# Layer weight loading in the local layers: the loader is hoisted, regrouped with Wqkv split in three, and layer 0 is loaded from the setup block

A Trainium2 kernel in raw Bass, reviewed for correctness before it was run.

## The reference

~~~python
import numpy as np
import jax
import jax.numpy as jnp
def _softmax(x, axis=-1):
    return jax.nn.softmax(x, axis=axis)
def _gelu(x):
    return jax.nn.gelu(x, approximate=True)
def _silu(x):
    return jax.nn.silu(x)
def _sigmoid(x):
    return jax.nn.sigmoid(x)
def _layernorm(x, axis=-1, eps=1e-05):
    m = jnp.mean(x, axis=axis, keepdims=True)
    v = jnp.var(x, axis=axis, keepdims=True)
    return (x - m) / jnp.sqrt(v + eps)
def _scatter_add(tgt, idx, src, axis=0):
    return tgt.at[idx].add(src)
def _segment_sum(src, seg, n):
    return jax.ops.segment_sum(src, seg, n)
kernel_name = 'mk_seq_preln_d1_jaxref_r8_71755c'
def setup_inputs(seed: int=0):
    np.random.seed(seed)
    _w = jnp.asarray
    def _L0_attn_setup():
        import jax, jax.numpy as jnp
        import numpy as np
        B, S, D, H = (2, 256, 128, 16)
        HD = D // H
        key = jax.random.key(seed)
        ks = jax.random.split(key, 16)
        sc = 0.02
        return {'hidden_states': jax.random.normal(ks[0], (B, S, D), jnp.float32), 'Wq': jax.random.normal(ks[1], (D, D), jnp.float32) * sc, 'bq': jnp.zeros((D,), jnp.float32), 'Wk': jax.random.normal(ks[2], (D, D), jnp.float32) * sc, 'bk': jnp.zeros((D,), jnp.float32), 'Wv': jax.random.normal(ks[3], (D, D), jnp.float32) * sc, 'bv': jnp.zeros((D,), jnp.float32), 'Wo': jax.random.normal(ks[4], (D, D), jnp.float32) * sc, 'bo': jnp.zeros((D,), jnp.float32), 'rel_W': jax.random.normal(ks[5], (3, 2 * D), jnp.float32) * sc, 'rel_b': jnp.zeros((3,), jnp.float32), 'logical_bias': jax.random.normal(ks[6], (H, 3), jnp.float32) * sc, 'gate_W': jax.random.normal(ks[7], (H, D), jnp.float32) * sc, 'gate_b': jnp.zeros((H,), jnp.float32)}
    _L0_attn_in = _L0_attn_setup()
    def _L0_ffn_setup():
        import jax, jax.numpy as jnp
        import numpy as np
        DIM = 128
        DEPTH = 6
        HEADS = 16
        DIM_HEAD = 64
        WINDOW = 32
        INNER = HEADS * DIM_HEAD
        DIM_INNER = int(DIM * 4 * 2 / 3)
        QK_SCALE = 8.0
        def shift_tokens(t):
            a, s = jnp.split(t, 2, -1)
            s = jnp.pad(s, ((0, 0), (1, 0), (0, 0)))[:, :-1]
            return jnp.concatenate([a, s], -1)
        def l2norm(t):
            return t / jnp.maximum(jnp.linalg.norm(t, axis=-1, keepdims=True), 1e-12)
        def rotate_half(x):
            x1, x2 = jnp.split(x, 2, -1)
            return jnp.concatenate([-x2, x1], -1)
        def rotary_tables(n):
            half = jnp.arange(0, DIM_HEAD, 2, dtype=jnp.float32)
            inv_freq = 1.0 / 10000.0 ** (half / DIM_HEAD)
            t = jnp.arange(n, dtype=jnp.float32)
            freqs = t[:, None] * inv_freq[None, :]
            freqs = jnp.concatenate([freqs, freqs], -1)
            base_scale = (half + 0.4 * DIM_HEAD) / (1.4 * DIM_HEAD)
            power = (t - n // 2) / (WINDOW // 2)
            scale = base_scale[None, :] ** power[:, None]
            scale = jnp.concatenate([scale, scale], -1)
            return (freqs, scale)
        def local_attention(q, k, v):
            b, h, n, d = q.shape
            w = WINDOW
            nw = n // w
            bq = q.reshape(b, h, nw, w, d)
            bk = k.reshape(b, h, nw, w, d)
            bv = v.reshape(b, h, nw, w, d)
            def look(t):
                p = jnp.pad(t, ((0, 0), (0, 0), (1, 0), (0, 0), (0, 0)))
                return jnp.concatenate([p[:, :, :nw], p[:, :, 1:]], axis=3)
            bk2, bv2 = (look(bk), look(bv))
            seq = jnp.arange(n).reshape(nw, w)
            seq_p = jnp.pad(seq, ((1, 0), (0, 0)), constant_values=-1)
            jt = jnp.concatenate([seq_p[:nw], seq_p[1:]], axis=1)
            it = seq[:, :, None]
            jb = jt[:, None, :]
            mask = (it < jb) | (it > jb + w) | (jb == -1)
            sim = jnp.einsum('bhwie,bhwje->bhwij', bq, bk2) * QK_SCALE
            sim = jnp.where(mask, -jnp.finfo(sim.dtype).max, sim)
            attn = jax.nn.softmax(sim, -1)
            out = jnp.einsum('bhwij,bhwje->bhwie', attn, bv2)
            return out.reshape(b, h, n, d)
        def attn_layer(x, Wqkv, qs, ksc, Wo):
            b, n, _ = x.shape
            qkv = x @ Wqkv
            q, k, v = jnp.split(qkv, 3, -1)
            sh = lambda t: t.reshape(b, n, HEADS, DIM_HEAD).transpose(0, 2, 1, 3)
            q, k, v = (sh(q), sh(k), sh(v))
            q = l2norm(q) * qs
            k = l2norm(k) * ksc
            freqs, scale = rotary_tables(n)
            cos, sin = (jnp.cos(freqs), jnp.sin(freqs))
            q = q * cos * scale + rotate_half(q) * sin * scale
            inv = 1.0 / scale
            k = k * cos * inv + rotate_half(k) * sin * inv
            out = local_attention(q, k, v)
            out = out.transpose(0, 2, 1, 3).reshape(b, n, INNER)
            return out @ Wo
        def ffn_layer(x, g, bln, W1, b1, W2, b2):
            mu = x.mean(-1, keepdims=True)
            var = ((x - mu) ** 2).mean(-1, keepdims=True)
            xn = (x - mu) / jnp.sqrt(var + 1e-05) * g + bln
            hg = xn @ W1 + b1
            a, gate = jnp.split(hg, 2, -1)
            return a * jax.nn.gelu(gate, approximate=False) @ W2 + b2
        key = jax.random.key(seed)
        ks = jax.random.split(key, 8)
        B, N = (2, 256)
        init = lambda k, shape: jax.random.normal(k, shape, jnp.float32) * 0.02
        return {'x': jax.random.normal(ks[0], (B, N, DIM), jnp.float32), 'Wqkv': init(ks[1], (DEPTH, DIM, 3 * INNER)), 'q_scale': jnp.ones((DEPTH, DIM_HEAD), jnp.float32), 'k_scale': jnp.ones((DEPTH, DIM_HEAD), jnp.float32), 'Wo': init(ks[2], (DEPTH, INNER, DIM)), 'ln_g': jnp.ones((DEPTH, DIM), jnp.float32), 'ln_b': jnp.zeros((DEPTH, DIM), jnp.float32), 'W1': init(ks[3], (DEPTH, DIM, 2 * DIM_INNER)), 'b1': jnp.zeros((DEPTH, 2 * DIM_INNER), jnp.float32), 'W2': init(ks[4], (DEPTH, DIM_INNER, DIM)), 'b2': jnp.zeros((DEPTH, DIM), jnp.float32)}
    _L0_ffn_in = _L0_ffn_setup()
    _d = {'L0_attn_hidden_states': _L0_attn_in['hidden_states'], 'L0_attn_Wq': _L0_attn_in['Wq'], 'L0_attn_bq': _L0_attn_in['bq'], 'L0_attn_Wk': _L0_attn_in['Wk'], 'L0_attn_bk': _L0_attn_in['bk'], 'L0_attn_Wv': _L0_attn_in['Wv'], 'L0_attn_bv': _L0_attn_in['bv'], 'L0_attn_Wo': _L0_attn_in['Wo'], 'L0_attn_bo': _L0_attn_in['bo'], 'L0_attn_rel_W': _L0_attn_in['rel_W'], 'L0_attn_rel_b': _L0_attn_in['rel_b'], 'L0_attn_logical_bias': _L0_attn_in['logical_bias'], 'L0_attn_gate_W': _L0_attn_in['gate_W'], 'L0_attn_gate_b': _L0_attn_in['gate_b'], 'L0_ffn_Wqkv': _L0_ffn_in['Wqkv'], 'L0_ffn_q_scale': _L0_ffn_in['q_scale'], 'L0_ffn_k_scale': _L0_ffn_in['k_scale'], 'L0_ffn_Wo': _L0_ffn_in['Wo'], 'L0_ffn_ln_g': _L0_ffn_in['ln_g'], 'L0_ffn_ln_b': _L0_ffn_in['ln_b'], 'L0_ffn_W1': _L0_ffn_in['W1'], 'L0_ffn_b1': _L0_ffn_in['b1'], 'L0_ffn_W2': _L0_ffn_in['W2'], 'L0_ffn_b2': _L0_ffn_in['b2']}
    _x0 = _d['L0_attn_hidden_states']
    _d['L0_attn_hidden_states'] = jax.random.normal(jax.random.fold_in(jax.random.key(seed), 1), (1, 2048, 128), dtype=_x0.dtype)
    del _x0
    return _d
def reference(L0_attn_hidden_states, L0_attn_Wq, L0_attn_bq, L0_attn_Wk, L0_attn_bk, L0_attn_Wv, L0_attn_bv, L0_attn_Wo, L0_attn_bo, L0_attn_rel_W, L0_attn_rel_b, L0_attn_logical_bias, L0_attn_gate_W, L0_attn_gate_b, L0_ffn_Wqkv, L0_ffn_q_scale, L0_ffn_k_scale, L0_ffn_Wo, L0_ffn_ln_g, L0_ffn_ln_b, L0_ffn_W1, L0_ffn_b1, L0_ffn_W2, L0_ffn_b2):
    def _L0_attn_ref(hidden_states, Wq, bq, Wk, bk, Wv, bv, Wo, bo, rel_W, rel_b, logical_bias, gate_W, gate_b):
        import jax, jax.numpy as jnp
        import numpy as np
        B, S, D, H = (2, 256, 128, 16)
        HD = D // H
        x = hidden_states
        b, s, d = x.shape
        h = gate_W.shape[0]
        hd = d // h
        scale = hd ** 0.5
        q = (x @ Wq.T + bq).reshape(b, s, h, hd)
        k = (x @ Wk.T + bk).reshape(b, s, h, hd)
        v = (x @ Wv.T + bv).reshape(b, s, h, hd)
        attn_scores = jnp.einsum('bihd,bjhd->bhij', q, k) / scale
        li = x @ rel_W[:, :d].T
        lj = x @ rel_W[:, d:].T
        logits = li[:, :, None, :] + lj[:, None, :, :] + rel_b
        relation_probs = jax.nn.softmax(logits, axis=-1)
        bias = jnp.einsum('bijk,hk->bhij', relation_probs, logical_bias)
        gate = jax.nn.sigmoid(x @ gate_W.T + gate_b)
        gate = jnp.transpose(gate, (0, 2, 1))[..., None]
        attn_scores = attn_scores + gate * bias
        attn_weights = jax.nn.softmax(attn_scores, axis=-1)
        out = jnp.einsum('bhij,bjhd->bihd', attn_weights, v).reshape(b, s, d)
        return out @ Wo.T + bo
    def _L0_ffn_ref(x, Wqkv, q_scale, k_scale, Wo, ln_g, ln_b, W1, b1, W2, b2):
        import jax, jax.numpy as jnp
        import numpy as np
        DIM = 128
        DEPTH = 6
        HEADS = 16
        DIM_HEAD = 64
        WINDOW = 32
        INNER = HEADS * DIM_HEAD
        DIM_INNER = int(DIM * 4 * 2 / 3)
        QK_SCALE = 8.0
        def shift_tokens(t):
            a, s = jnp.split(t, 2, -1)
            s = jnp.pad(s, ((0, 0), (1, 0), (0, 0)))[:, :-1]
            return jnp.concatenate([a, s], -1)
        def l2norm(t):
            return t / jnp.maximum(jnp.linalg.norm(t, axis=-1, keepdims=True), 1e-12)
        def rotate_half(x):
            x1, x2 = jnp.split(x, 2, -1)
            return jnp.concatenate([-x2, x1], -1)
        def rotary_tables(n):
            half = jnp.arange(0, DIM_HEAD, 2, dtype=jnp.float32)
            inv_freq = 1.0 / 10000.0 ** (half / DIM_HEAD)
            t = jnp.arange(n, dtype=jnp.float32)
            freqs = t[:, None] * inv_freq[None, :]
            freqs = jnp.concatenate([freqs, freqs], -1)
            base_scale = (half + 0.4 * DIM_HEAD) / (1.4 * DIM_HEAD)
            power = (t - n // 2) / (WINDOW // 2)
            scale = base_scale[None, :] ** power[:, None]
            scale = jnp.concatenate([scale, scale], -1)
            return (freqs, scale)
        def local_attention(q, k, v):
            b, h, n, d = q.shape
            w = WINDOW
            nw = n // w
            bq = q.reshape(b, h, nw, w, d)
            bk = k.reshape(b, h, nw, w, d)
            bv = v.reshape(b, h, nw, w, d)
            def look(t):
                p = jnp.pad(t, ((0, 0), (0, 0), (1, 0), (0, 0), (0, 0)))
                return jnp.concatenate([p[:, :, :nw], p[:, :, 1:]], axis=3)
            bk2, bv2 = (look(bk), look(bv))
            seq = jnp.arange(n).reshape(nw, w)
            seq_p = jnp.pad(seq, ((1, 0), (0, 0)), constant_values=-1)
            jt = jnp.concatenate([seq_p[:nw], seq_p[1:]], axis=1)
            it = seq[:, :, None]
            jb = jt[:, None, :]
            mask = (it < jb) | (it > jb + w) | (jb == -1)
            sim = jnp.einsum('bhwie,bhwje->bhwij', bq, bk2) * QK_SCALE
            sim = jnp.where(mask, -jnp.finfo(sim.dtype).max, sim)
            attn = jax.nn.softmax(sim, -1)
            out = jnp.einsum('bhwij,bhwje->bhwie', attn, bv2)
            return out.reshape(b, h, n, d)
        def attn_layer(x, Wqkv, qs, ksc, Wo):
            b, n, _ = x.shape
            qkv = x @ Wqkv
            q, k, v = jnp.split(qkv, 3, -1)
            sh = lambda t: t.reshape(b, n, HEADS, DIM_HEAD).transpose(0, 2, 1, 3)
            q, k, v = (sh(q), sh(k), sh(v))
            q = l2norm(q) * qs
            k = l2norm(k) * ksc
            freqs, scale = rotary_tables(n)
            cos, sin = (jnp.cos(freqs), jnp.sin(freqs))
            q = q * cos * scale + rotate_half(q) * sin * scale
            inv = 1.0 / scale
            k = k * cos * inv + rotate_half(k) * sin * inv
            out = local_attention(q, k, v)
            out = out.transpose(0, 2, 1, 3).reshape(b, n, INNER)
            return out @ Wo
        def ffn_layer(x, g, bln, W1, b1, W2, b2):
            mu = x.mean(-1, keepdims=True)
            var = ((x - mu) ** 2).mean(-1, keepdims=True)
            xn = (x - mu) / jnp.sqrt(var + 1e-05) * g + bln
            hg = xn @ W1 + b1
            a, gate = jnp.split(hg, 2, -1)
            return a * jax.nn.gelu(gate, approximate=False) @ W2 + b2
        for i in range(DEPTH):
            x = attn_layer(shift_tokens(x), Wqkv[i], q_scale[i], k_scale[i], Wo[i]) + x
            x = ffn_layer(shift_tokens(x), ln_g[i], ln_b[i], W1[i], b1[i], W2[i], b2[i]) + x
        return x
    x = L0_attn_hidden_states
    x = x + _L0_attn_ref(_layernorm(x, axis=-1), L0_attn_Wq, L0_attn_bq, L0_attn_Wk, L0_attn_bk, L0_attn_Wv, L0_attn_bv, L0_attn_Wo, L0_attn_bo, L0_attn_rel_W, L0_attn_rel_b, L0_attn_logical_bias, L0_attn_gate_W, L0_attn_gate_b)
    x = x + _L0_ffn_ref(_layernorm(x, axis=-1), L0_ffn_Wqkv, L0_ffn_q_scale, L0_ffn_k_scale, L0_ffn_Wo, L0_ffn_ln_g, L0_ffn_ln_b, L0_ffn_W1, L0_ffn_b1, L0_ffn_W2, L0_ffn_b2)
    return x
_drawn_inputs = setup_inputs
def setup_inputs(seed=0):
    import zlib
    import numpy as np
    out = dict(_drawn_inputs(seed))
    spreads = {'L0_attn_bq': (0.0, 0.8),
     'L0_attn_bk': (0.0, 2.0),
     'L0_attn_bv': (0.0, 0.371),
     'L0_attn_bo': (0.0, 0.1),
     'L0_attn_rel_b': (0.0, 2.0),
     'L0_attn_gate_b': (0.0, 2.0),
     'L0_ffn_q_scale': (1.0, 0.6),
     'L0_ffn_k_scale': (1.0, 0.6),
     'L0_ffn_ln_g': (1.0, 0.6),
     'L0_ffn_ln_b': (0.0, 0.8),
     'L0_ffn_b1': (0.0, 0.8),
     'L0_ffn_b2': (0.0, 0.1)}
    factors = {'L0_attn_Wq': 8.0,
     'L0_attn_Wk': 8.0,
     'L0_attn_Wv': 8.0,
     'L0_attn_rel_W': 64.0,
     'L0_attn_logical_bias': 64.0,
     'L0_attn_gate_W': 64.0,
     'L0_ffn_W1': 3.627,
     'L0_ffn_W2': 3.573}
    for name, (base, spread) in spreads.items():
        noise = np.random.default_rng([zlib.crc32(name.encode()), seed]).standard_normal(out[name].shape)
        drawn = base * np.exp(spread * noise) if base else spread * noise
        out[name] = jnp.asarray(drawn.astype(out[name].dtype))
    for name, factor in factors.items():
        out[name] = (out[name] * factor).astype(out[name].dtype)
    return out
~~~

## The kernel before

This version passed the check below.

Parts that the change does not touch are left out, as marked.

~~~python
from contextlib import ExitStack
import numpy as np
import concourse.bass as bass
from concourse import mybir
ALU = mybir.AluOpType
ACT = mybir.ActivationFunctionType
F32 = mybir.dt.float32
BF16 = mybir.dt.bfloat16
FP16 = mybir.dt.float16
AX = mybir.AxisListType
P = 128
S = 2048
D = 128
NB = S // P
H, HD = 16, 8
HH = H // 2
G = 16
NG = P // G
CH = 64
NC_ = S // CH
TERMS = ((0, 0), (0, 1), (0, 2), (1, 0), (1, 1), (2, 0))
GUARD_ROW = len(TERMS) * HD
LEAD = 22
LAYERS = 6
NT = LAYERS * NB
LH, LD = 16, 64
PAIRS = LH // 2
INNER = LH * LD
WIN = 32
NW = P // WIN
FF = D * 4 * 2 // 3
QK_SCALE = 8.0
FC = ((0, P), (P, P), (2 * P, FF - 2 * P))
NWL = 15
def take_waits(eng, count):
    eng.sem_inc(count, 1)
def prepare(nc, io, keep):
    with ExitStack() as ctx:
        sb = lambda n, s, d=F32: ctx.enter_context(nc.sbuf_tensor(n, s, d))
        sem = lambda n: ctx.enter_context(nc.semaphore(n))
        x_in, q_parts = keep["x_res"], keep["q_parts"]
        ident, tmask, dmask = keep["ident"], keep["tmask"], keep["dmask"]
        bn = sb("bn", [P, NB, 6])
        mv = sb("mv", [P, NB, 2])
        rstd = sb("rstd", [P, NB])
        half = sb("half", [P, NB])
        xn = sb("xn", [P, NB, D])
        xnT = sb("xnT", [P, S])
        w_nat = sb("w_nat", [P, 4, D])
        wT = sb("wT", [P, 4, D])
        gate_nat = sb("gate_nat", [H, D])
        rel_nat = sb("rel_nat", [3, 2, D])
        smallT = sb("smallT", [P, H + 6])
        bq = sb("bq", [P, 1])
        bk = sb("bk", [P, 1])
        bv_rows = sb("bv_rows", [P, D])
        bo_rows = sb("bo_rows", [P, D])
        gate_b_rows = sb("gate_b_rows", [P, H])
        rel_b_rows = sb("rel_b_rows", [P, 3])
        lb_rows = sb("lb_rows", [P, H, 3])
        w_lj = sb("w_lj", [P, 2, P])
        b_drel = sb("b_drel", [P, 2])
        li_raw = sb("li_raw", [P, NC_, 4])
        d_lb = sb("d_lb", [P, H])
        full = sb("full", [P, S])
        rest = sb("rest", [P, S])
        part = sb("part", [P, 3, S], BF16)
        tok = sb("tok", [P, NB, H + 4])
        pick8 = sb("pick8", [P, NG, P // G, G])
        pick2 = sb("pick2", [P, 2, 2, G, CH // G])
        w_tok = sb("w_tok", [P, H + 4])
        ps = ctx.enter_context(nc.psum_tensor("ps_prep", [P, 8, 512], F32))
# ... lines 73 to 81 left out
        XN_READY, DIFF_READY, Q_SPLIT, K_SPLIT, GATE_X = "xn", "diff", "q", "k", "g"
# ... lines 83 to 85 left out
        def _(dve):
# ... lines 87 to 105 left out
            def bank():
                group[0] += 1
                dve.wait_ge(mm, group[0])
                return ps[:, (group[0] - 1) % 8, :]
            dve.tensor_copy(wT[:].rearrange("p a b -> p (a b)"), bank()).then_inc(ev, 1)
            dve.tensor_copy(smallT[:], bank()[:, 0:H + 6]).then_inc(ev, 1)
# ... lines 112 to 114 left out
            for half in range(2):
                o = H + 3 * half
                for c, (a, b) in enumerate(((1, 0), (0, 1), (2, 0), (2, 1))):
                    wa, wb = smallT[:, o + a:o + a + 1], smallT[:, o + b:o + b + 1]
                    if half == 0:
                        last = dve.tensor_tensor(w_tok[:, H + c:H + c + 1], wa, wb, ALU.subtract)
                    else:
                        k = c % 2
                        last = dve.tensor_tensor(w_lj[:, c // 2, CH * k:CH * (k + 1)], wa.broadcast_to([P, CH]),
# ... lines 124 to 252 left out
        def _(g):
# ... lines 254 to 260 left out
            for tile, value in ((keep["kst"][32:64, :, :], 1.0), (keep["kst"][96:128, :, :], 1.0),
                                (keep["zrow"][:], 0.0), (keep["qst"][:], 0.0)):
                g.memset(tile, value).then_inc(pool, 1)
                n += 1
                g.wait_ge(pool, n)
        @block.sync
        def _(sp):
# ... lines 268 to 279 left out
            ):
                sp.dma_start(dst, src).then_inc(loads, 16)
                count += 1
            assert count == LOADS
            sp.wait_ge(v, marks[Q_SPLIT])
            for a in range(3):
                sp.dma_start(q_parts[a], part[:, a, :]).then_inc(stored, 16)
            sp.wait_ge(v, marks[K_SPLIT])
            for a in range(3):
                sp.dma_start(io["k_parts"][a], part[:, a, :]).then_inc(stored, 16)
            sp.wait_ge(stored, 16 * 6)
            sp.wait_ge(pool, 5)
            for hp in range(2):
                for t, (_, b) in enumerate(TERMS):
                    r = 64 * hp + HD * t
                    src = io["k_parts"][b].rearrange("(pair hp d) s -> hp d pair s", hp=2, d=HD)[hp]
                    sp.dma_start(keep["kst"][r:r + HD, :, :], src).then_inc(stored, 16)
            for hp in range(2):
                for t, (a, _) in enumerate(TERMS):
                    src = q_parts[a].rearrange("(pair hp d) s -> hp d pair s", hp=2, d=HD)[hp]
                    sp.dma_start(io["q_stack"][hp, HD * t:HD * (t + 1)], src).then_inc(stored, 16)
                sp.dma_start(io["q_stack"][hp, GUARD_ROW:GUARD_ROW + 3].rearrange("r pair (b i) -> r (pair b) i", i=P),
                             keep["zrow"][:].unsqueeze(1).broadcast_to([3, H // 2 * NB, P])).then_inc(stored, 16)
            sp.wait_ge(stored, 16 * (18 + 14))
LOADS = 17
TOK_GROUP = 2 + 4 + 8 + 4 + 8 + 1
def attention(nc, io, keep):
    with ExitStack() as ctx:
        sb = lambda n, s, d=F32: ctx.enter_context(nc.sbuf_tensor(n, s, d))
        sem = lambda n: ctx.enter_context(nc.semaphore(n))
# ... lines 310 to 331 left out
        psA = ctx.enter_context(nc.psum_tensor("psA", [P, 2, 512], F32))
        psB = ctx.enter_context(nc.psum_tensor("psB", [P, 2, 2, 512], F32))
        psO = ctx.enter_context(nc.psum_tensor("psO", [P, 512], F32))
        psM = ctx.enter_context(nc.psum_tensor("psM", [P, 512], F32))
# ... lines 336 to 364 left out
        QD = 2
        PD = 2 * 2
# ... lines 367 to 388 left out
        def _(pe):
            def scores(dst, par, half, jb):
                for hl in range(HH):
                    h = HH * half + hl
# ... lines 393 to 401 left out
            def a_tile(a, ul, jb, block_no):
                pe.wait_ge(a_read, a) if not (isinstance(a, int) and a == 0) else None
                if ul % 2 == 0 and jb == 0:
                    par = (ul // 2) % 2
# ... lines 406 to 422 left out
            def through_m(kind, n, unit, ul):
                pe.wait_ge(m_read, n) if not (isinstance(n, int) and n == 0) else None
                if kind in ("max0", "max1"):
                    u = 1 if kind == "max1" else 0
# ... lines 427 to 586 left out
        def _(dve):
            k = [0]
            def a_max(a, ul, ja):
                dve.wait_ge(a_done, a + 1)
                src, dst = psA[:].rearrange("p a b -> p (a b)"), colmax[:, ul % 2, :]
                if ja == 0:
                    dve.tensor_copy(dst, src).then_inc(a_read, 1)
                else:
                    dve.wait_ge(a_read, a)
                    dve.tensor_tensor(dst, src, dst, ALU.max).then_inc(a_read, 1)
            def recip(n, q, part):
                if part == 0:
                    dve.wait_ge(rs_done, n + 1)
# ... lines 600 to 602 left out
                dve.tensor_scalar(rel_sum[:, q % 2, cols], rel_sum[:, q % 2, cols], 1.0, None, ALU.add).then_inc(r1_done, 1)
                dve.wait_ge(r1_done, 4 * n + part + 1)
                dve.reciprocal(rel_p[:, q % 2, cols], rel_sum[:, q % 2, cols]).then_inc(rr_done, 1)
            def read_m(kind, n, unit, chain):
# ... lines 607 to 706 left out
        def _(sp):
            def queries(block_no, par):
                t0 = block_no * P
                for hp in range(2):
                    src = io["q_stack"][hp]
                    src = src[:, :, t0:t0 + P] if isinstance(t0, int) else src[:, :, bass.ds(t0, P)]
                    sp.dma_start(qst[64 * hp:64 * hp + GUARD_ROW + 3, par, hp::2, :], src).then_inc(q_dma[par], 16)
            def chunk_out(c, cm):
                sp.wait_ge(rq_done, c * 4 + 4)
# ... lines 716 to 721 left out
            def chunk_in(c, cm, par):
                sp.wait_ge(p_dma[cm % 2], c // 2 * 16 + 16)
                take_waits(sp, sp_waits)
                for k in range(2):
                    for part, t, times in ((0, 0, 3), (1, 3, 1)):
# ... lines 727 to 733 left out
                        if times > 1:
                            src = src.unsqueeze(0).broadcast_to([times, G, CH // G * S])
                        sp.dma_start(dst, src).then_inc(pst_dma[cm], 16)
            def guards(read, ul):
                sp.wait_ge(m_read, read)
                par, half = (ul // 2) % 2, ul % 2
                for hp in range(2):
                    h0 = HH * half + hp
                    r = 64 * hp + GUARD_ROW
                    dst = qst[r:r + 3, par, h0:h0 + HH - 1:2, :]
                    sp.dma_start(dst, guardT[12 * hp:12 * (hp + 1), :]).then_inc(guard_dma, 16)
            def body(it, first=False, last=False):
                for ul in range(4):
# ... lines 747 to 760 left out
            def store(blk, read):
# ... lines 762 to 764 left out
                dst = dst[:, blk, :] if isinstance(blk, int) else dst[:, bass.ds(blk, 1), :].rearrange("p a d -> p (a d)")
                sp.dma_start(dst, x1[:]).then_inc(x1_dma, 16)
            queries(0, 0)
            queries(1, 1)
# ... lines 769 to 778 left out
def global_attention(nc, ctx, io):
    sb = lambda n, s, d=F32: ctx.enter_context(nc.sbuf_tensor(n, s, d))
# ... lines 781 to 792 left out
def at(ap, dim1):
    if isinstance(dim1, int):
        return ap[:, dim1]
    names = "abcdef"[:len(ap.shape) - 2]
    one = ap[:, bass.ds(dim1, 1)]
    free = " ".join(names)
    return one.rearrange(f"p o {free} -> p (o {names[0]}) {' '.join(names[1:])}")
def local_layers(nc, io):
    with ExitStack() as ctx:
        sb = lambda n, s, d=F32: ctx.enter_context(nc.sbuf_tensor(n, s, d))
        sem = lambda n: ctx.enter_context(nc.semaphore(n))
        wqkv = sb("wqkv", [P, 2, 3 * INNER])
        wo = sb("wo", [P, 2, PAIRS * D])
        w1 = sb("w1", [P, 2, 2 * FF])
        w2 = sb("w2", [P, 2, 3 * D])
        b1_rows = sb("b1_rows", [P, 2, 2 * FF])
        b2_rows = sb("b2_rows", [P, 2, D])
        ln_cols = sb("ln_cols", [P, 2, 2])
        scale_rows = sb("scale_rows", [P, 2, 4 * LD])
        xa = sb("xa", [P, NB + 1, D])
        xm = sb("xm", [P, NB + 1, D])
# ... lines 814 to 821 left out
        tab = sb("tab", [P, 2, 4, LD])
        sq = sb("sq", [P, INNER])
        t1 = sb("t1", [P, 2, INNER])
        t2 = sb("t2", [P, 2, INNER])
        ssq = sb("ssq", [P, 2, LH])
        rnq = sb("rnq", [P, 2, LH])
        rnk = sb("rnk", [P, LH])
        kn = sb("kn", [P, INNER])
        qT = sb("qT", [P, 2, PAIRS, P])
        kT = sb("kT", [P, 2, PAIRS, 2, WIN + P])
        vs = sb("vs", [P, 2, INNER])
        v2 = sb("v2", [P, 2, NW, 2, PAIRS, LD])
        mx = sb("mx", [P, LH])
        pr = sb("pr", [P, PAIRS, 2, 2 * WIN])
        den = sb("den", [P, LH])
        rden = sb("rden2", [P, LH])
        prT = sb("prT", [P, PAIRS, P])
        ot = sb("ot", [P, INNER])
        otT = sb("otT", [P, PAIRS, P])
        bn = sb("bn2", [P, 6])
        mv = sb("mv2", [P, 2])
        var = sb("var", [P, 1])
        rstd = sb("rstd2", [P, 1])
        half1 = sb("half1", [P, 2 * LH])
        has_prev = sb("has_prev", [P, NB])
        prev = sb("prev", [P, 1])
        xn = sb("xn2", [P, D])
        xnT = sb("xnT2", [P, P])
        hs = sb("hs", [P, 2, FF])
        gs = sb("gs", [P, FF])
        gT = sb("gT", [P, 3, P])
        xmb = sb("xmb", [P, D])
        bn16 = sb("bn16", [P, NB, 6])
        mv16 = sb("mv16", [P, NB, 2])
        rs16 = sb("rs16", [P, NB])
        R = [ctx.enter_context(nc.psum_tensor(f"R{i}", [P, 2, 512], F32)) for i in range(4)]
        flat = [r[:].rearrange("p a b -> p (a b)") for r in R]
        names = """init_dma init_dve init_pool w_dma xs_f_dma xT_done xT_ready q_done k_done v_done sq_done
            tq_done tk_done ssq_done clamp_done rn_done add_done kn_done qT_done kT_done qT_ready kT_ready
            s_done mx_done sub_done scaled_done exp_done sum_done rden_done pT_done pT_ready pv2_done o_ready
            oT_done oT_ready wo_done x2_done st_done lnv_done eps_done rstd_done xn_done xnT_done xnT_ready h_done
            hb_done gelu_done g_done gT_done gT_ready w2_done xmb_done x3_done v_ready tab_done prev_done q_added out_dma
            pool_taken dve_taken sp_taken""".split()
        m = {n: sem(n) for n in names}
        xs_a_dma = [sem("xs_a_dma0"), sem("xs_a_dma1")]
        v2_dma = [sem("v2_dma0"), sem("v2_dma1")]
        with nc.Block() as block:
            @block.sync
            def _(sp):
                for dst, src in ((xm[:, 1:NB + 1, :], io["x1"].rearrange("(b p) d -> p b d", p=P)),
                                 (rope[:], io["rope"]), (mask32[:], io["mask"]), (ident[:], io["ident"])):
                    sp.dma_start(dst, src).then_inc(m["init_dma"], 16)
            @block.gpsimd
            def _(pool):
                n = 0
                for tile, value in ((half1[:], -0.5), (vs[:], 0.0), (v2[:], 0.0), (kT[:], 0.0)):
                    pool.memset(tile, value).then_inc(m["init_pool"], 1)
                    n += 1
                pool.wait_ge(m["init_dve"], 2)
                pool.wait_ge(m["init_pool"], n)
                pool.tensor_scalar(mv16[:, :, 1], mv16[:, :, 1], 1e-5, None, ALU.add).then_inc(m["init_pool"], 1)
                pool.wait_ge(m["init_pool"], n + 1)
                pool.tensor_tensor(rs16[:], mv16[:, :, 1], half1[:, 0:NB], ALU.pow).then_inc(m["init_pool"], 1)
            @block.vector
            def _(dve):
                dve.wait_ge(m["init_dma"], 16 * 4)
                for b in range(NB):
                    last = dve.bn_stats(bn16[:, b, :], xm[:, b + 1, :])
                last.then_inc(m["init_dve"], 1)
                dve.wait_ge(m["init_dve"], 1)
                for b in range(NB):
                    last = dve.bn_aggr(mv16[:, b, :], bn16[:, b, :])
                last.then_inc(m["init_dve"], 1)
                dve.memset(xa[:, 0, :], 0.0)
                dve.memset(xm[:, 0, :], 0.0)
                dve.memset(has_prev[:, 0:1], 0.0)
                dve.memset(has_prev[:, 1:NB], 1.0)
                dve.tensor_copy(identb[:], ident[:])
                dve.tensor_copy(mask[:, 0, :], mask32[:, 0, :])
                dve.tensor_copy(mask[:, 1:NB, :], mask32[:, 1:2, :].broadcast_to([P, NB - 1, 2 * WIN]))
                dve.wait_ge(m["init_pool"], 6)
                dve.tensor_tensor(xa[:, 1:NB + 1, :], xm[:, 1:NB + 1, :], mv16[:, :, 0:1].broadcast_to([P, NB, D]),
                                  ALU.subtract).then_inc(m["init_dve"], 1)
                dve.wait_ge(m["init_dve"], 3)
                dve.tensor_tensor(xa[:, 1:NB + 1, :], xa[:, 1:NB + 1, :], rs16[:].unsqueeze(2).broadcast_to([P, NB, D]),
                                  ALU.mult).then_inc(m["x3_done"], NB)
        def wp(n):
            return (n // NB) % 2
        def steps(eng, step):
            for s in range(4):
# ... lines 912 to 917 left out
        def stages(s):
            if isinstance(s, int):
                return s < NT, 1 <= s <= NT, 2 <= s <= NT + 1, 3 <= s
            return True, True, True, True
        def slot(tile, n, k=0):
            if isinstance(n, int):
                return tile[:, n + k, :]
            return tile[:, bass.ds(n + k, 1), :].rearrange("p a f -> p (a f)")
        with nc.Block() as block:
            @block.tensor
            def _(pe):
# ... lines 929 to 931 left out
                def project(n, par, which, bank, done):
                    w = at(wqkv, wp(n))
                    for c in range(2):
                        last = pe.matmul(R[bank][:, c, :], xsT[:, par, :],
                                         w[:, INNER * which + 512 * c:INNER * which + 512 * (c + 1)], start=True, stop=True)
                    last.then_inc(m[done], 1)
                def step(s, par):
                    a, b, o, c = stages(s)
                    n, u, k = s - 1, s - 2, s - 3
                    if a:
                        if isinstance(s, int) and s == 0:
                            turn_x(0, 0)
                        wait(pe, m["w_dma"], (s // NB + 1) * (16 * NWL))
                        wait(pe, m["xT_ready"], s + 1)
                        wait(pe, m["x3_done"], s - 3 + NB)
                        project(s, par, 0, 0, "q_done")
                    if o:
                        wait(pe, m["exp_done"], u + 1)
                        wait(pe, m["tk_done"], min(u + 2, NT) if isinstance(u, int) else u + 2)
                        wait(pe, m["sq_done"], 2 * min(u + 2, NT) if isinstance(u, int) else 2 * u + 4)
                        for i in range(PAIRS):
                            last = pe.transpose(flat[1][:, P * i:P * (i + 1)], pr[:, i].rearrange("p a b -> p (a b)"), ident[:])
                        last.then_inc(m["pT_done"], 1)
# ... lines 955 to 957 left out
                    if o:
                        wait(pe, m["pT_ready"], u + 1)
                        wait(pe, v2_dma[par], (u // 2 + 1) * 160)
                        wait(pe, m["x2_done"], u)
                        for i in range(PAIRS):
                            for w in range(NW):
                                last = pe.matmul(flat[3][WIN * w:WIN * (w + 1), P * i:P * (i + 1)],
# ... lines 965 to 995 left out
                    if a:
                        wait(pe, m["q_added"], s + 1)
                        if c:
                            wait(pe, m["xnT_ready"], k + 1)
                        wait(pe, m["xT_ready"], min(s + 2, NT) if isinstance(s, int) else s + 2)
                        for i in range(PAIRS):
                            last = pe.transpose(flat[1][:, P * i:P * (i + 1)], t1[:, 0, P * i:P * (i + 1)], ident[:])
# ... lines 1003 to 1053 left out
            def _(act):
                def copy(dst, src, ready):
                    act.activation(dst, src, ACT.Copy).then_inc(m[ready], 1)
                def xT_out(n, par):
                    wait(act, m["xT_done"], n + 1)
# ... lines 1059 to 1120 left out
            def _(pool):
                def table(n, par):
                    wait(pool, m["w_dma"], (n // NB + 1) * (16 * NWL))
                    wait(pool, m["tk_done"], n - 1)
                    pool.tensor_tensor(tab[:, par].rearrange("p a b -> p (a b)"), slot(rope, n % NB),
                                       slot(scale_rows, wp(n)), ALU.mult).then_inc(m["tab_done"], 1)
                def root(i, n, dst):
                    wait(pool, m["ssq_done"], 2 * n + 1 + i)
                    take_waits(pool, m["pool_taken"])
                    pool.tensor_scalar(ssq[:, i, :], ssq[:, i, :], 1e-24, None, ALU.max).then_inc(m["clamp_done"], 1)
                    wait(pool, m["clamp_done"], 2 * n + 1 + i)
                    pool.tensor_tensor(dst, ssq[:, i, :], half1[:, 0:LH], ALU.pow).then_inc(m["rn_done"], 1)
                def step(s, par):
                    a, b, o, c = stages(s)
# ... lines 1135 to 1175 left out
            def _(dve):
                def rotate(s, par, i, bank, done):
                    wait(dve, *((m["q_done"], s + 1) if i == 0 else (m["sq_done"], 2 * s + 2)))
                    wait(dve, m["tab_done"], s + 1)
                    wait(dve, m["qT_done" if i == 0 else "kn_done"], s)
                    q = flat[bank].rearrange("p (h d) -> p h d", d=LD)
                    o1 = t1[:, i, :].rearrange("p (h d) -> p h d", d=LD)
                    o2 = t2[:, i, :].rearrange("p (h d) -> p h d", d=LD)
                    tb = lambda row, lo, hi: tab[:, par, row, lo:hi].unsqueeze(1).broadcast_to([P, LH, hi - lo])
                    dve.tensor_tensor(o1, q, tb(2 * i, 0, LD), ALU.mult)
                    hd = LD // 2
                    dve.tensor_tensor(o2[:, :, 0:hd], q[:, :, hd:LD], tb(2 * i + 1, 0, hd), ALU.mult)
                    dve.tensor_tensor(o2[:, :, hd:LD], q[:, :, 0:hd], tb(2 * i + 1, hd, LD), ALU.mult).then_inc(m[done], 1)
                def squares(s, i):
                    wait(dve, m["sq_done"], 2 * s + 1 + i)
# ... lines 1191 to 1193 left out
                def step(s, par):
# ... lines 1195 to 1225 left out
                    if c:
                        wait(dve, m["xnT_done"], k + 1)
                        wait(dve, m["h_done"], k)
                        l = slot(ln_cols, wp(k))
                        dve.tensor_scalar(xnT[:], flat[1][:, 0:P], l[:, 0:1], l[:, 1:2], ALU.mult, ALU.add)\
                           .then_inc(m["xnT_ready"], 1)
                        wait(dve, m["h_done"], k + 1)
                        wait(dve, m["g_done"], k)
                        dve.tensor_tensor(hs[:], R[0][:, :, 0:FF], slot(b1_rows, wp(k)).rearrange("p (a f) -> p a f", a=2),
                                          ALU.add).then_inc(m["hb_done"], 1)
                    if c:
                        wait(dve, m["gelu_done"], k + 1)
                        wait(dve, m["gT_done"], k)
                        dve.tensor_tensor(gs[:], hs[:, 0, :], hs[:, 1, :], ALU.mult).then_inc(m["g_done"], 1)
                    if b:
                        wait(dve, m["s_done"], n + 1)
                        dve.tensor_reduce(mx[:], flat[3].rearrange("p (h k) -> p h k", k=2 * WIN), AX.X, ALU.max)\
                           .then_inc(m["mx_done"], 1)
                        wait(dve, m["mx_done"], n + 1)
                        wait(dve, m["pT_done"], n)
                        dve.tensor_tensor(pr[:].rearrange("p i a k -> p (i a) k"),
                                          flat[3].rearrange("p (h k) -> p h k", k=2 * WIN),
                                          mx[:].unsqueeze(2).broadcast_to([P, LH, 2 * WIN]), ALU.subtract)\
                           .then_inc(m["sub_done"], 1)
                    if a:
                        rotate(s, par, 1, 1, "tk_done")
                    if c:
                        wait(dve, m["w2_done"], k + 1)
                        wait(dve, m["xmb_done"], k + 1)
                        for q in range(2):
                            if not isinstance(k, int) or k + 2 - q >= 2:
                                dve.wait_ge(xs_a_dma[q], ((k + 2 - q) // 2) * 48)
                        dve.tensor_tensor(slot(xa, k % NB, 1), flat[0][:, 512:512 + D], xmb[:], ALU.add)\
                           .then_inc(m["x3_done"], 1)
                    if a:
                        squares(s, 1)
                    if o:
                        wait(dve, m["wo_done"], u + 1)
                        dve.tensor_tensor(slot(xm, u % NB, 1), flat[3][:, 0:D], slot(xa, u % NB, 1), ALU.add)\
                           .then_inc(m["x2_done"], 1)
                steps(dve, step)
            @block.sync
            def _(sp):
                def load(l):
                    par = l % 2
                    def vec(name, lo, n):
                        return io[name][l:l + 1, lo:lo + n] if isinstance(l, int) else io[name][bass.ds(l, 1), lo:lo + n]
                    def mat(name, r0, r1):
                        a = io[name]
                        return a[l, r0:r1, :] if isinstance(l, int) else a[bass.ds(l, 1), r0:r1, :].rearrange("a r c -> (a r) c")
                    def to(tile, lo, hi, rows=P):
                        if isinstance(l, int):
                            return tile[0:rows, par, lo:hi]
                        return tile[0:rows, bass.ds(par, 1), lo:hi].rearrange("p a f -> p (a f)")
                    wide = lambda v: v.rearrange("a f -> (a f)").partition_broadcast(P)
                    hd = LD // 2
                    jobs = (
                        (to(wqkv, 0, 3 * INNER), mat("Wqkv", 0, D)),
                        (to(wo, 0, PAIRS * D).rearrange("p (c n) -> p c n", n=D),
                         mat("Wo2", 0, INNER).rearrange("(c p) n -> p c n", p=P)),
                        (to(w1, 0, 2 * FF), mat("W1", 0, D)),
                        (to(w2, 0, 2 * D).rearrange("p (c n) -> p c n", n=D),
                         mat("W2", 0, 2 * P).rearrange("(c p) n -> p c n", p=P)),
                        (to(w2, 2 * D, 3 * D, FF - 2 * P), mat("W2", 2 * P, FF)),
                        (to(b1_rows, 0, 2 * FF), wide(vec("b1", 0, 2 * FF))),
                        (to(b2_rows, 0, D), wide(vec("b2", 0, D))),
                        (to(ln_cols, 0, 1), vec("ln_g", 0, D).rearrange("a f -> f a")),
                        (to(ln_cols, 1, 2), vec("ln_b", 0, D).rearrange("a f -> f a")),
                    ) + tuple(
                        (to(scale_rows, 2 * LD * i + o, 2 * LD * i + o + w), wide(vec(name, lo, w)))
                        for i, name in enumerate(("q_scale", "k_scale"))
                        for o, lo, w in ((0, 0, LD), (LD, hd, hd), (LD + hd, 0, hd))
                    )
                    for dst, src in jobs:
                        sp.dma_start(dst, src).then_inc(m["w_dma"], 16)
                    return len(jobs)
                def shift(dst, src, n, done):
                    b = n % NB
                    take_waits(sp, m["sp_taken"])
                    if isinstance(n, int):
                        own, before = src[:, b + 1, :], src[P - 1:P, b, D // 2:D]
                    else:
                        own = src[:, bass.ds(b + 1, 1), :].rearrange("p a f -> p (a f)")
                        before = src[P - 1:P, bass.ds(b, 1), D // 2:D].rearrange("p a f -> p (a f)")
                    sp.dma_start(dst[:, 0:D // 2], own[:, 0:D // 2]).then_inc(done, 16)
                    sp.dma_start(dst[1:P, D // 2:D], own[0:P - 1, D // 2:D]).then_inc(done, 16)
                    sp.dma_start(dst[0:1, D // 2:D], before).then_inc(done, 16)
                def shift_a(n, par):
                    wait(sp, m["x3_done"], n + 1)
                    wait(sp, m["xT_done"], n - 1)
                    shift(xs_a[:, par, :], xa, n, xs_a_dma[par])
                def step(s, par):
                    a, b, o, c = stages(s)
                    u = s - 2
                    if a and (not isinstance(s, int) or s + 1 < NT):
                        shift_a(s + 1, 1 - par)
                    if a:
                        wait(sp, m["v_ready"], s + 1)
                        take_waits(sp, m["sp_taken"])
                        wait(sp, m["pv2_done"], s - 1)
                        for hp in range(2):
                            cols = slice(PAIRS * LD * hp, PAIRS * LD * (hp + 1))
                            r = 2 * WIN * hp
                            v = lambda lo, hi, w: v2[r + lo:r + hi, par, w, hp, :, :].rearrange("p i d -> p (i d)")
                            sp.dma_start(v(0, WIN, 0), vs[P - WIN:P, 1 - par, cols]).then_inc(v2_dma[par], 16)
                            sp.dma_start(v(WIN, 2 * WIN, 0), vs[0:WIN, par, cols]).then_inc(v2_dma[par], 16)
                            for w in range(1, NW):
                                sp.dma_start(v(0, 2 * WIN, w), vs[WIN * (w - 1):WIN * (w + 1), par, cols])\
                                  .then_inc(v2_dma[par], 16)
                    if o:
                        wait(sp, m["x2_done"], u + 1)
                        take_waits(sp, m["sp_taken"])
                        wait(sp, m["xn_done"], u)
                        shift(xs_f, xm, u, m["xs_f_dma"])
                def pair(i):
                    step(i * 2, 0)
                    step(i * 2 + 1, 1)
                half = NB // 2
                assert load(0) == NWL
                shift_a(0, 0)
                for s in range(4):
                    step(s, s % 2)
                    if s == 1:
                        load(1)
                with sp.Fori(2, half) as i:
                    pair(i)
                with sp.Fori(1, LAYERS - 1) as l:
                    pair(l * half)
                    pair(l * half + 1)
                    sp.wait_ge(m["x3_done"], NB * l + NB)
                    take_waits(sp, m["sp_taken"])
                    load(l + 1)
                    with sp.Fori(2, half) as i:
                        pair(l * half + i)
                with sp.Fori((LAYERS - 1) * half, LAYERS * half - 1) as i:
                    pair(i)
                for s in range(NT - 2, NT + 3):
                    step(s, s % 2)
        with nc.Block() as block:
            @block.sync
            def _(sp):
                sp.dma_start(xm[:, 1:NB + 1, :], io["x1"].rearrange("(b p) d -> p b d", p=P)).then_inc(m["init_dma"], 16)
                sp.wait_ge(m["init_dve"], 4)
                sp.dma_start(io["out"].rearrange("a (b p) d -> p (a b) d", p=P), xa[:, 1:NB + 1, :]).then_inc(m["out_dma"], 16)
                sp.wait_ge(m["out_dma"], 16)
            @block.vector
            def _(dve):
                dve.wait_ge(m["init_dma"], 16 * 5)
                dve.tensor_tensor(xa[:, 1:NB + 1, :], xa[:, 1:NB + 1, :], xm[:, 1:NB + 1, :], ALU.add)\
                   .then_inc(m["init_dve"], 1)
def global_constants():
    r = np.arange(P)
    term = r % 64 // G
    return {
        "ident": np.eye(P, dtype=np.float32),
        "tmask": np.stack([(term == 0) | (term == 3), term == 1, term == 2], 1).astype(np.float32),
        "dmask": (r[:, None] % G == np.arange(G)[None]).astype(np.float32),
    }
def local_constants():
    f = np.float32
    half = np.arange(0, LD, 2, dtype=f)
    freqs = np.arange(S, dtype=f)[:, None] * (f(1.0) / f(10000.0) ** (half / f(LD)))[None, :]
    freqs = np.concatenate([freqs, freqs], -1)
    base = (half + f(0.4 * LD)) / f(1.4 * LD)
    power = (np.arange(S, dtype=f) - f(S // 2)) / f(WIN // 2)
# ... lines 1391 to 1400 left out
    first = banned | ((np.arange(P) < WIN)[:, None] & (key < 0)[None])
    return {"rope": np.ascontiguousarray(rope),
            "mask": np.stack([np.where(b, f(-1e25), f(0)) for b in (first, banned)], 1).astype(f)}
def program(nc, x, wq, bq, wk, bk, wv, bv, wo, bo, rel_w, rel_b, logical_bias, gate_w, gate_b,
            wqkv, q_scale, k_scale, wo2, ln_g, ln_b, w1, b1, w2, b2, ident, tmask, dmask, rope, mask, out):
    io = {
        "x": x, "Wq": wq, "bq": bq, "Wk": wk, "bk": bk, "Wv": wv, "bv": bv, "Wo": wo, "bo": bo, "rel_W": rel_w,
        "rel_b": rel_b, "logical_bias": logical_bias, "gate_W": gate_w, "gate_b": gate_b, "Wqkv": wqkv,
        "q_scale": q_scale, "k_scale": k_scale, "Wo2": wo2, "ln_g": ln_g, "ln_b": ln_b, "W1": w1, "b1": b1,
        "W2": w2, "b2": b2, "ident": ident, "tmask": tmask, "dmask": dmask, "rope": rope, "mask": mask, "out": out,
        "q_parts": nc.dram_tensor("q_parts", [3, D, S], BF16, kind="Internal").ap(),
        "q_stack": nc.dram_tensor("q_stack", [2, GUARD_ROW + 3, H // 2, S], BF16, kind="Internal").ap(),
        "k_parts": nc.dram_tensor("k_parts", [3, D, S], BF16, kind="Internal").ap(),
        "p_parts": nc.dram_tensor("p_parts", [NC_, 2, P, S], FP16, kind="Internal").ap(),
        "x1": nc.dram_tensor("x1", [S, D], F32, kind="Internal").ap(),
# ... lines 1416 to 1419 left out
_INS = [f"L0_attn_{n}" for n in ("hidden_states", "Wq", "bq", "Wk", "bk", "Wv", "bv", "Wo", "bo", "rel_W", "rel_b",
                                 "logical_bias", "gate_W", "gate_b")]
_INS += [f"L0_ffn_{n}" for n in ("Wqkv", "q_scale", "k_scale", "Wo", "ln_g", "ln_b", "W1", "b1", "W2", "b2")]
def kernel(**inputs):
    import numpy as _np
# ... lines 1425 to 1432 left out
    for name, a in given.items():
        arrays[f"in_{name}"] = a
        args.append(nc.dram_tensor(f"in_{name}", a.shape, _mybir.dt.from_np(a.dtype), kind="ExternalInput").ap())
    out = nc.dram_tensor("out_x", [1, S, D], F32, kind="ExternalOutput").ap()
    program(nc, *args, out)
    return _run(nc, [arrays], core_ids=[0]).results[0]["out_x"]
~~~

## The change

The six local layers keep their weights in two alternating slots, and layer 0's load used to be issued only when the main block began. The change moves `load` out to `local_layers`, so that the sync engine can issue layer 0's transfers in the setup block, behind the four setup DMAs and under the layer-norm work there. It also splits the 12 KB-per-partition `Wqkv` copy into its q, k and v thirds and arranges the jobs in three groups of similar size. `NWL` rises to 17 to match the new number of transfers.

~~~diff
--- before.py
+++ after.py
@@ -30,9 +30,9 @@
 NW = P // WIN
 FF = D * 4 * 2 // 3
 QK_SCALE = 8.0
 FC = ((0, P), (P, P), (2 * P, FF - 2 * P))
-NWL = 15
+NWL = 17
 def take_waits(eng, count):
     eng.sem_inc(count, 1)
 def prepare(nc, io, keep):
     with ExitStack() as ctx:
@@ -864,14 +864,57 @@
             pool_taken dve_taken sp_taken""".split()
         m = {n: sem(n) for n in names}
         xs_a_dma = [sem("xs_a_dma0"), sem("xs_a_dma1")]
         v2_dma = [sem("v2_dma0"), sem("v2_dma1")]
+        def load(sp, l):
+            par = l % 2
+            def vec(name, lo, n):
+                return io[name][l:l + 1, lo:lo + n] if isinstance(l, int) else io[name][bass.ds(l, 1), lo:lo + n]
+            def mat(name, r0, r1):
+                a = io[name]
+                return a[l, r0:r1, :] if isinstance(l, int) else a[bass.ds(l, 1), r0:r1, :].rearrange("a r c -> (a r) c")
+            def to(tile, lo, hi, rows=P):
+                if isinstance(l, int):
+                    return tile[0:rows, par, lo:hi]
+                return tile[0:rows, bass.ds(par, 1), lo:hi].rearrange("p a f -> p (a f)")
+            wide = lambda v: v.rearrange("a f -> (a f)").partition_broadcast(P)
+            hd = LD // 2
+            wqkv_part = lambda i: (to(wqkv, INNER * i, INNER * (i + 1)),
+                                   io["Wqkv"][l, :, INNER * i:INNER * (i + 1)] if isinstance(l, int) else
+                                   io["Wqkv"][bass.ds(l, 1), :, INNER * i:INNER * (i + 1)].rearrange("a r c -> (a r) c"))
+            scales = [
+                (to(scale_rows, 2 * LD * i + o, 2 * LD * i + o + w), wide(vec(name, lo, w)))
+                for i, name in enumerate(("q_scale", "k_scale"))
+                for o, lo, w in ((0, 0, LD), (LD, hd, hd), (LD + hd, 0, hd))
+            ]
+            jobs = (
+                (wqkv_part(0),
+                 (to(w2, 0, 2 * D).rearrange("p (c n) -> p c n", n=D),
+                  mat("W2", 0, 2 * P).rearrange("(c p) n -> p c n", p=P)),
+                 (to(w2, 2 * D, 3 * D, FF - 2 * P), mat("W2", 2 * P, FF)),
+                 (to(b1_rows, 0, 2 * FF), wide(vec("b1", 0, 2 * FF))),
+                 (to(b2_rows, 0, D), wide(vec("b2", 0, D)))),
+                (wqkv_part(1),
+                 (to(w1, 0, 2 * FF), mat("W1", 0, D)),
+                 (to(ln_cols, 0, 1), vec("ln_g", 0, D).rearrange("a f -> f a")),
+                 (to(ln_cols, 1, 2), vec("ln_b", 0, D).rearrange("a f -> f a")),
+                 *scales[0:2]),
+                (wqkv_part(2),
+                 (to(wo, 0, PAIRS * D).rearrange("p (c n) -> p c n", n=D),
+                  mat("Wo2", 0, INNER).rearrange("(c p) n -> p c n", p=P)),
+                 *scales[2:6]),
+            )
+            assert sum(len(part) for part in jobs) == NWL
+            for part in jobs:
+                for dst, src in part:
+                    sp.dma_start(dst, src).then_inc(m["w_dma"], 16)
         with nc.Block() as block:
             @block.sync
             def _(sp):
                 for dst, src in ((xm[:, 1:NB + 1, :], io["x1"].rearrange("(b p) d -> p b d", p=P)),
                                  (rope[:], io["rope"]), (mask32[:], io["mask"]), (ident[:], io["ident"])):
                     sp.dma_start(dst, src).then_inc(m["init_dma"], 16)
+                load(sp, 0)
             @block.gpsimd
             def _(pool):
                 n = 0
                 for tile, value in ((half1[:], -0.5), (vs[:], 0.0), (v2[:], 0.0), (kT[:], 0.0)):
@@ -1265,41 +1308,8 @@
                            .then_inc(m["x2_done"], 1)
                 steps(dve, step)
             @block.sync
             def _(sp):
-                def load(l):
-                    par = l % 2
-                    def vec(name, lo, n):
-                        return io[name][l:l + 1, lo:lo + n] if isinstance(l, int) else io[name][bass.ds(l, 1), lo:lo + n]
-                    def mat(name, r0, r1):
-                        a = io[name]
-                        return a[l, r0:r1, :] if isinstance(l, int) else a[bass.ds(l, 1), r0:r1, :].rearrange("a r c -> (a r) c")
-                    def to(tile, lo, hi, rows=P):
-                        if isinstance(l, int):
-                            return tile[0:rows, par, lo:hi]
-                        return tile[0:rows, bass.ds(par, 1), lo:hi].rearrange("p a f -> p (a f)")
-                    wide = lambda v: v.rearrange("a f -> (a f)").partition_broadcast(P)
-                    hd = LD // 2
-                    jobs = (
-                        (to(wqkv, 0, 3 * INNER), mat("Wqkv", 0, D)),
-                        (to(wo, 0, PAIRS * D).rearrange("p (c n) -> p c n", n=D),
-                         mat("Wo2", 0, INNER).rearrange("(c p) n -> p c n", p=P)),
-                        (to(w1, 0, 2 * FF), mat("W1", 0, D)),
-                        (to(w2, 0, 2 * D).rearrange("p (c n) -> p c n", n=D),
-                         mat("W2", 0, 2 * P).rearrange("(c p) n -> p c n", p=P)),
-                        (to(w2, 2 * D, 3 * D, FF - 2 * P), mat("W2", 2 * P, FF)),
-                        (to(b1_rows, 0, 2 * FF), wide(vec("b1", 0, 2 * FF))),
-                        (to(b2_rows, 0, D), wide(vec("b2", 0, D))),
-                        (to(ln_cols, 0, 1), vec("ln_g", 0, D).rearrange("a f -> f a")),
-                        (to(ln_cols, 1, 2), vec("ln_b", 0, D).rearrange("a f -> f a")),
-                    ) + tuple(
-                        (to(scale_rows, 2 * LD * i + o, 2 * LD * i + o + w), wide(vec(name, lo, w)))
-                        for i, name in enumerate(("q_scale", "k_scale"))
-                        for o, lo, w in ((0, 0, LD), (LD, hd, hd), (LD + hd, 0, hd))
-                    )
-                    for dst, src in jobs:
-                        sp.dma_start(dst, src).then_inc(m["w_dma"], 16)
-                    return len(jobs)
                 def shift(dst, src, n, done):
                     b = n % NB
                     take_waits(sp, m["sp_taken"])
                     if isinstance(n, int):
@@ -1340,22 +1350,21 @@
                 def pair(i):
                     step(i * 2, 0)
                     step(i * 2 + 1, 1)
                 half = NB // 2
-                assert load(0) == NWL
                 shift_a(0, 0)
                 for s in range(4):
                     step(s, s % 2)
                     if s == 1:
-                        load(1)
+                        load(sp, 1)
                 with sp.Fori(2, half) as i:
                     pair(i)
                 with sp.Fori(1, LAYERS - 1) as l:
                     pair(l * half)
                     pair(l * half + 1)
                     sp.wait_ge(m["x3_done"], NB * l + NB)
                     take_waits(sp, m["sp_taken"])
-                    load(l + 1)
+                    load(sp, l + 1)
                     with sp.Fori(2, half) as i:
                         pair(l * half + i)
                 with sp.Fori((LAYERS - 1) * half, LAYERS * half - 1) as i:
                     pair(i)
~~~

## The check

The check is the build for the chip, then a run in the instruction-level simulator with its race detector on. The run must end, and the outputs must be finite and agree with the reference within bounds. The ways it can end:

A. it passes
B. a data race: two accesses to the same memory (SBUF, PSUM or DRAM) that nothing orders, a PSUM bank conflict among them
C. a semaphore race: a wait that different increments can meet, or an increment or clear that is not ordered with a wait and can change what the wait sees
D. deadlock or hang: instructions wait on each other for ever, whether the build finds the cycle, the simulator stops, or the run times out
E. NaN or inf turns up in an output or on the way
F. wrong values: finite, but they differ from the reference by more than the check allows
G. a read of memory that was never written or still holds another tile's data, or an access out of bounds
H. the build refuses the kernel: no space, an operand or instruction that the hardware rules do not allow, or a check of the builder such as low-precision accumulation
I. the chip stops the program with an error

## The review, before the run

**Count of increments.** The groups hold 5 (q third, two `w2` pieces, `b1_rows`, `b2_rows`), 6 (k third, `w1`, two `ln_cols`, two scales) and 6 (v third, `wo`, four scales). That is 17, and `assert sum(len(part) for part in jobs) == NWL` agrees. Each DMA adds 16, so a layer adds 272. The waits on `w_dma` in view, in the tensor step and in the pool's `table`, ask for `(s // NB + 1) * (16 * NWL)` or the same with `n`, and follow the constant. The last layer needs 1632, well below the 48 · 160 = 7680 that each `v2_dma` already reaches.

**Can a later load meet an earlier wait?** Layer 0 needs 272, and only `load(sp, 0)` has been issued until the sync engine finishes step 1. That step waits `v_ready` at 2, which lies behind the tensor engine's own wait for 272. Layer 2's load follows `pair(l * half)`, whose `v_ready` wait lies behind the tensor engine's wait for 544. The load generations therefore stay ordered, as before.

**DMAs in flight over the block boundary.** This is the new element and deserves the least trust. Nothing in the setup block waits for `w_dma`, so the 17 transfers may still be landing when the main block starts. `w_dma` is allocated on the outer `ctx`. `x3_done` and `init_dma` already carry counts from one block to a later one, so a count survives the boundary. `pe` waits for all 272 before `project`, and the pool waits before it reads `scale_rows`. The vector engine's reads of `ln_cols` and `b1_rows` sit behind `xnT_done` and `h_done`, downstream of the tensor engine.

**Who else touches the destinations in the setup block.** The pool writes `half1`, `vs`, `v2`, `kT`, `mv16` and `rs16`. The vector engine writes `bn16`, `mv16`, `xa`, `xm`, `has_prev`, `identb` and `mask`. None of these is a weight tile.

**Reuse of attention's SBUF.** The weight tiles are the first allocations and probably overlap tensors of the previous phase. Their first write now comes one block boundary earlier. The old setup block already wrote `xm`, `rope`, `vs`, `v2` and `kT` directly after attention, relying on the same boundary. A stray attention DMA would have to be unwaited. `chunk_in` waits for the part stores, and the `x1` store must already be waited for because setup reads `io["x1"]`. The tail of attention is not shown, so a small doubt stays.

**Slot reuse.** `load(sp, 1)` writes slot 1 for the first time. `load(sp, l + 1)` still follows `sp.wait_ge(m["x3_done"], NB * l + NB)` and `take_waits`. Since `x3_done` starts at 16, that means layer l−1 has finished all sixteen blocks.

**Shapes and offsets.** The destination `to(wqkv, INNER * i, INNER * (i + 1))` is [128, 1024]. The source has 128 rows of 1024 at a pitch of 3072. In the dynamic form, `"a r c -> (a r) c"` merges a dimension of size 1 whose stride is exactly 128 · 3072. The destination merge `p a f -> p (a f)` over a partial row is already used for `w2` and `scale_rows`. The three thirds tile all 3072 columns. Every other job is carried over unchanged, and rows 85–127 of the third `w2` chunk stay unwritten as before.

**Scope and build.** `load` is defined after every tile and after `m`, and closes over names that are not rebound. All three calls pass `sp`, and the old definition is gone. Two more register-addressed DMAs per loop trip cost a little register space on the sync engine. Each partition row is a 4 KB run, so descriptor counts are small.

**Start of the main block.** `shift_a(0, 0)` now comes first. It needs `x3_done` at 1, and setup leaves it at 16. The setup DMAs are issued ahead of the weights, so `init_dma` still reaches 64.

**Numerics.** The same bytes reach the same addresses and no arithmetic changes.

Chances: A 89%, B 4%, C 2%, D 1%, E 0.5%, F 1%, G 0.5%, H 1.5%, I 0.5%.

Forecast: A.

## The result

The version passed the check.

## Which parts matter

Each of these was run through the same check:

- the change without its part at lines 34 to 34 (from `NWL = 15`) of the kernel before: was refused by the build ("AssertionError:  /   line 1428, in program: local_layers(nc, io) /   line 911, in local_layers: @block.sync")

## Why

**The count.** `load` issues 5 + 6 + 6 = 17 transfers, each adding 16 to `w_dma`, so a layer adds 272. The tensor engine and the pool's `table` both wait for `(… // NB + 1) * (16 * NWL)`, which is 272, 544 and so on up to 1632. Each of these is the whole total of every load up to that layer.

That matters because all 17 transfers share one semaphore and land in any order. A wait for the full total of what has been issued cannot be met by some transfers while another is outstanding. The next load must not start adding early. `load(sp, 1)` follows step 1 of the sync engine, whose `wait(sp, m["v_ready"], s + 1)` asks for 2, and the tensor engine has passed its wait for 272 before it projects anything.

**The slip that was run.** With `NWL = 15` kept and the rest of the change in place, the build stops with "AssertionError:", raised through "line 911, in local_layers: @block.sync". Line 911 is the setup block's sync function, which calls `load(sp, 0)`. The assertion there is `assert sum(len(part) for part in jobs) == NWL`.

Without that assertion (not run), the first wait would ask for 240 of 272, two transfers short. The last would ask for 1440 of 1632, twelve short. Projections could then read weights that had not landed.

**Transfers crossing the block boundary.** Nothing in the setup block waits on `w_dma`. The semaphore and the weight tiles are allocated on the outer `ctx`, so both outlive that block. `x3_done` already carried its first 16 counts from setup into the main block in the version before. The tensor engine's wait for 272 stands ahead of the first `project`.

Had the loader written a tile that setup also writes, such as `vs`, `v2`, `kT` or `xm`, two unordered writes would have met (not run). It writes only the weight, bias, layer-norm and scale tiles, and the rest of the setup block touches none of them.

**Reusing a slot.** `load(sp, l + 1)` overwrites the slot of layer l − 1. It still follows `sp.wait_ge(m["x3_done"], NB * l + NB)`. The counter starts at 16, so for l = 1 the value 32 means all sixteen blocks of layer 0 are finished. Moving this load ahead of both that wait and the two `pair` calls before it could overwrite weights of layer l − 1 still in use (not run).

**The split of Wqkv.** Destination and source both use `INNER * i` to `INNER * (i + 1)`, so three pieces of 1024 columns cover 3072 exactly. A wrong offset on one side, with the width kept, could leave columns unwritten or misplaced (not run).

**Not settled.** The one part left out shows that the constant and the job list must agree. No run isolates the early issue, the new order of jobs or the split. The end of the attention phase is not printed, so its ordering against the earlier weight writes rests on the pass alone. So does the ordering of the readers of `wo`, `w1`, `w2` and `b2_rows`, which the printed lines do not show.

## On a chip

The pass does not say whether loading layer 0 earlier saves time on a chip; nothing shown measures it. The Trainium skill's page "DMA: Bandwidth & Descriptors" says that transfers in flight are not ordered against each other, and the code's waits for the full total on `w_dma` do not need them to be. How a block's end behaves on a chip while transfers are still in flight is covered by nothing shown.

## The review in hindsight

The forecast was right. The deciding step was to sum the three groups, 5 + 6 + 6 = 17, and to tie the sum to the waits: "so a layer adds 272". The run with `NWL` left at 15 confirms that the constant has to follow the job list, since the assertion stops the build.

The second useful step was to single out the transfers that may outlive the setup block as the place of least trust. The review closed it with three facts: `w_dma` lives on the outer context, the tensor engine waits for all 272 before `project`, and nothing the pool or the vector engine writes in setup is a weight tile.

One gap is small and real. The review follows the readers of `wqkv`, `scale_rows`, `ln_cols` and `b1_rows`, but says nothing about who reads `wo`, `w1`, `w2` or `b2_rows`. It should have marked these as resting on unseen lines, as it did for the tail of attention.

## What to carry to other kernels

When transfers that share a semaphore are split or merged, recount the increments and check that every wait scales with the new total. An assertion that ties the job list to the constant turns a forgotten update into a build error, as the run above shows. When a load is moved to an earlier block, check that its semaphore and tiles outlive that block, that nothing else there, and no earlier work still in flight, touches the tiles' memory, and that every engine's first read is ordered after a wait for the full count.
